# A change to a kernel

A Trainium2 kernel in raw Bass. Each change is traced through the code before it is run; then its result is given, and at the end why.

## The inputs

The reference program's inputs, by name, type and shape:

~~~text
x: float32 [32, 128, 128]
ctx_1024: float32 [32, 120, 128]
fside_BxSxS2_0: float32 [32, 128, 120]
mask_BxSxS2_ik1: int32 [32, 128, 120]
mask_1x1xSxS2_bk1: bool [1, 1, 128, 120]
g_xattn: float32 [2]
g_ffn: float32 [2]
L0_xattn_wq_k: float32 [128, 128]
L0_xattn_wq_b: float32 [128]
L0_xattn_wk_k: float32 [128, 128]
L0_xattn_wk_b: float32 [128]
L0_xattn_wv_k: float32 [128, 128]
L0_xattn_wv_b: float32 [128]
L0_xattn_wo_k: float32 [128, 128]
L0_xattn_wo_b: float32 [128]
L0_ffn_Wg: float32 [128, 8]
L0_ffn_W1: float32 [8, 128, 512]
L0_ffn_b1: float32 [8, 512]
L0_ffn_W2: float32 [8, 512, 128]
L0_ffn_b2: float32 [8, 128]
L1_xattn_w_q: float32 [128, 128]
L1_xattn_b_q: float32 [128]
L1_xattn_w_k: float32 [128, 128]
L1_xattn_b_k: float32 [128]
L1_xattn_w_v: float32 [128, 128]
L1_xattn_b_v: float32 [128]
L1_xattn_w_o: float32 [128, 128]
L1_xattn_b_o: float32 [128]
L1_ffn_Wg: float32 [8, 128]
L1_ffn_W1: float32 [8, 512, 128]
L1_ffn_b1: float32 [8, 512]
L1_ffn_Wo: float32 [128, 256]
L1_ffn_bo: float32 [128]
~~~

## The kernel

This version passes the check below. Parts that the changes do not touch are left out, as marked.

~~~python
from contextlib import ExitStack
import concourse.bass as bass
from concourse import mybir
B, S, S2, D = 32, 128, 120, 128
H = 16
DH = D // H
E = 8
HID0 = 512
HID1 = 256
TOPK = 2
TOKENS = B * S
CAP = -(-TOKENS * TOPK * 105 // (E * 100))
SLOTS = E * CAP
CB = 4
NCH = B // CB
CT = CB * S
CK = CB * S2
RING = 3
RING_Y = 8
# ... lines 20 to 25 left out
SCALE = 1.0 / float(DH) ** 0.5
NEG_ADD = -998244352.0
NEG_SET = -float(2 ** 100)
SKIP = float(2 ** 20)
ALU = mybir.AluOpType
ACT = mybir.ActivationFunctionType
F32 = mybir.dt.float32
F32R = mybir.dt.float32r
BF16 = mybir.dt.bfloat16
I32 = mybir.dt.int32
U32 = mybir.dt.uint32
# ... lines 37 to 50 stand in the diff
R_UP, R_SG, R_GA, R_ACC = 3, 3, 4, 3
UNITS = B * PAIRS_E
class Waits:
    def __init__(self, eng):
        self.eng, self.stood = eng, {}
    def wait_ge(self, sem, value):
        if value > self.stood.get(sem.name, 0):
            self.stood[sem.name] = value
            self.eng.wait_ge(sem, value)
# ... lines 60 to 73 stand in the diff
OUT = dict(project=1, add=2)
def after_slot(j):
    return out_slot(j) + OUT["add"] + 1
SLOTS_MAIN = out_slot(NCH - 1) + 1
SLOTS_ALL = after_slot(NCH - 1) + POST["send"] + CB * TOPK + 1
def step_count(n, k):
    return n * ROUTE_STEPS + k if n < NCH else NCH * ROUTE_STEPS + (n - NCH) * WEIGH_STEPS + k
def flamingo(nc, t, out, scratch):
    top = ExitStack()
    def sem(name):
        return top.enter_context(nc.semaphore(name))
    def sems(name, n):
        return [sem(f"{name}{k}_") for k in range(n)]
    def sb(stack, name, shape, dt=F32):
        return stack.enter_context(nc.sbuf_tensor(name, shape, dt))
# ... lines 89 to 98 left out
    tg_f = sb(top, "tanh_g_ffn", [S, 2])
# ... lines 100 to 106 left out
    xn = sb(top, "xn_rows", [S, 3, CB, D])
    xnT = sb(top, "xn_T", [D, 2, CT])
    stats = sb(top, "ln_stats", [S, 2, CB, 6])
    mv = sb(top, "ln_mean_var", [S, 2, CB, 2])
    rs = sb(top, "ln_rstd", [S, 2, 6, CB])
    slot_w = sb(top, "slot_weight", [S, TOPK, B])
    slot_put = sb(top, "slot_put", [S, TOPK, B], I32)
    slot_get = sb(top, "slot_get", [S, TOPK, B], I32)
    ps = top.enter_context(nc.psum_tensor("psum", [128, 8, 512], F32))
# ... lines 116 to 127 left out
    ixf = sb(top, "r_index_f", [S, TOPK, CB])
    oh = sb(top, "r_onehot", [S, TOPK, CB, E])
    oh_b = sb(top, "r_onehot_sum", [S, CB, E], BF16)
    run_b = sb(top, "r_running", [S, E], BF16)
    run_f = sb(top, "r_running_f", [S, E])
    tot_f = sb(top, "r_chunk_total", [S, E])
    prod = sb(top, "r_prod", [S, TOPK, CB, E])
    pos = sb(top, "r_pos", [S, TOPK, CB])
    keep = sb(top, "r_keep", [S, TOPK, CB])
    dest = sb(top, "r_dest", [S, TOPK, CB])
    tmp = sb(top, "r_tmp", [S, TOPK, CB])
    gate_e = sb(top, "r_gate", [S, 3, CB])
    class Attention:
        def __init__(self, stack, l):
# ... lines 142 to 149 left out
            self.expS = buf("exp", [S, RING_E, 4, S2])
# ... lines 151 to 171 left out
    feed = ExitStack()
    got = sb(feed, "got_rows", [128, RING_Y, TOPK, D])
    xTs = sb(feed, "xn_T_out", [D, CT])
    xT1 = sb(feed, "xn_T1", [D, 2, CT])
    vw = sb(feed, "w1_T", [D, E, 2 * HID1])
    vlast = sb(feed, "w1_last", [D, 2, 2 * HID1])
    vo = sb(feed, "wo_T", [128, 2, D])
    not_last = sb(feed, "not_last", [D, 1])
    vbo = sb(feed, "bo_rows1", [S, D])
# ... lines 181 to 186 stand in the diff
    k_flat = kop[:].rearrange("p a b c d -> p (a b c d)")
    def laid(flat, dt, lo, n, width):
        return flat.bitcast(dt)[:, lo:lo + n * width].rearrange("p (s n) -> p s n", s=n)
    sg, ga, acc = (laid(q_flat, F32, lo * CT, n, CT) for lo, n in ((0, R_SG), (R_SG, R_GA), (R_SG + R_GA, R_ACC)))
    total, gT = (laid(k_flat, F32, lo * CT, 2, HID1) for lo in (2 * E + 4, 2 * E + 5))
    atts = (att0, att1)
    q_dram, k_dram = (scratch[n] for n in ("q", "k"))
    S_BANKS, T_BANKS, BANK_AV = (0, 1, 2), (3, 4), 5
# ... lines 195 to 197 left out
    ld_first, ld_w, ld_rows = sem("ld_first"), sem("ld_w"), sems("ld_rows", 2)
    const, kop_zero, spread0 = sem("const"), sem("kop_zero"), sem("spread0")
    spare_in = sem("spare_rows")
    cols_done, tanh_done, bo_done, run0 = sem("cols"), sem("tanh"), sem("bo"), sem("r_run0")
    ln_stats, ln_aggr, ln_pow, ln_rstd = sems("ln_stats", 2), sems("ln_aggr", 2), sems("ln_pow", 2), sems("ln_rstd", 2)
    ln_norm, ln_T, ln_Tout = sems("ln_norm", 2), sems("ln_T", 2), sems("ln_Tout", 2)
    mm_q, q_proj, q_part, q_left, q_out, q_in = sem("mm_q"), sem("q_proj"), sem("q_part"), sem("q_left"), sem("q_out"), sems("q_in", RING)
    mm_k, k_proj, k_part, k_left, k_out, k_in = sem("mm_k"), sem("k_proj"), sem("k_part"), sem("k_left"), sem("k_out"), sems("k_in", RING)
    x_bias, mm_v, v_done = sem("x_bias"), sem("mm_v"), sem("v_rows")
    mask_in, neg_done, group_in = sem("mask"), sem("neg"), sems("group", 2)
    score, row_max, exp_done, turned, taken_v, taken_a = sem("score"), sem("row_max"), sem("exp"), sem("exp_turned"), sem("exp_T_v"), sem("exp_T_a")
    inverse, inv_spread, inv_T, inv_rows, v_spread, av, o_T, mm_o, x_new = sem("inverse"), sem("spread_inv"), sem("inv_T"), sem("inv_rows"), sem("spread_v"), sem("av"), sem("o_T"), sem("out_project"), sem("x_new")
# ... lines 210 to 216 stand in the diff
    f_turn, f_gT, f_out, f_x, out_sem = sem("f_turn"), sem("f_gT"), sem("f_out"), sem("f_x"), sem("out")
    def wait_rows(on, c):
        if c == 0:
            on.wait_ge(ld_first, 96)
        else:
            on.wait_ge(ld_rows[min(c, 2) - 1], 32)
    def wait_x(on, l, c):
        if l == 0:
            wait_rows(on, c)
        else:
            on.wait_ge(combine, 2 * CB * (c + 1))
# ... lines 228 to 231 left out
    def group_rows(n):
        full_, part_ = divmod(JOBS[n][2], 128)
        return full_, part_
    def wait_taken(on, G):
        if G < 0:
            return
        l, (u, r) = G // (4 * B), divmod(G % (4 * B), 4)
# ... lines 239 to 249 left out
    def of_unit(w):
        i, p = divmod(w, PAIRS_E)
        c, b = divmod(i, CB)
        return i, c, b, p
    def row_behind(w, lag, at):
        i, p = divmod(w, PAIRS_E)
        return i - lag if p == at and 0 <= i - lag < B else None
    def tensor_program(pe):
        on = Waits(pe)
# ... lines 259 to 268 left out
        def turn_rows(who, n):
            bank = misc(("T", who, n), ln_Tout[who], n + 1)
            on.wait_ge(ld_first, 96)
            on.wait_ge(ln_norm[who], CB * (n + 1))
            for b in range(CB):
                ins = pe.transpose(bank[:, b * S:(b + 1) * S], xn[:, ln_slot(who, n), b, :], ident[:, :])
            ins.then_inc(ln_T[who], 1)
# ... lines 276 to 279 left out
        def project_k(C):
            l, c = divmod(C, NCH)
# ... lines 282 to 285 left out
        def project_v(C):
            l, c = divmod(C, NCH)
# ... lines 288 to 290 left out
            for b in range(CB):
                ins = pe.matmul(bank[0:S2, b * D:(b + 1) * D], ctxT[:, (c * CB + b) * S2:(c * CB + b + 1) * S2], wv[:, l, :], start=True, stop=True)
            ins.then_inc(mm_v, 1)
        def scores(l, i, r):
            U, (c, b) = l * B + i, divmod(i, CB)
# ... lines 296 to 302 left out
            pe.matmul(bank, ident_b, atts[l].neg[:, k, bb:bb + 1, :].broadcast_to([S, 4, S2]), start=True, stop=False)
            for u in range(2):
                pt = 2 * r + u
                ins = pe.matmul(bank[:, 2 * u:2 * u + 2, :], qop[:, C % RING, pt, b * S:(b + 1) * S],
                                kop[:, C % RING, pt, :, b * S2:(b + 1) * S2], start=False, stop=(u == 1))
            ins.then_inc(score, 1)
        def turn_exps(l, i, r):
            G = 4 * (l * B + i) + r
            on.wait_ge(exp_done, G + 1)
            wait_taken(on, G - 2)
            for u in range(4):
                ins = pe.transpose(ps[0:S2, T_BANKS[G % 2], u * S:(u + 1) * S], atts[l].expS[:, G % RING_E, u, :], ident[:, :])
            ins.then_inc(turned, 1)
        def weighted_sums(l, i):
# ... lines 317 to 322 left out
            for g in range(4):
                for j in range(4):
                    h, rows = 4 * j + g, slice(32 * j, 32 * j + 32)
                    ins = pe.matmul(sums[rows], vx[:, k2, h * 32:(h + 1) * 32], atts[l].expT[:, k2, h, :], start=(g == 0), stop=(g == 3), skip_group_check=True)
            ins.then_inc(av, 1)
# ... lines 328 to 332 left out
        def out_project(l, c):
# ... lines 334 to 336 left out
            for b in range(CB):
                ins = pe.matmul(bank[:, b * D:(b + 1) * D], atts[l].oT[:, (CB * c + b) % RING_O, :], wo[:, l, :], start=True, stop=True)
            ins.then_inc(mm_o, 1)
        def gate_logits(n):
            bank = misc(("gate", n), rt, step_count(n, 1))
            on.wait_ge(ln_Tout[1], n + 1)
            for b in range(CB):
                ins = pe.matmul(bank[:, b * E:(b + 1) * E], xnT[:, 1, b * S:(b + 1) * S], wg[:, n // NCH, :], start=True, stop=True)
            ins.then_inc(mm_gate, 1)
        def ranks(n):
            bank = misc(("rank", n), rt, step_count(n, 10))
            on.wait_ge(run0, 2)
            on.wait_ge(rt, step_count(n, 8))
            for b in range(CB):
                srcs = [(tri_b, oh_b[:, b, :])] + [(ones_b, oh_b[:, j, :]) for j in range(b)] + [(ones_b, run_b[:, :])]
                for s_, (lhs, rhs) in enumerate(srcs):
                    ins = pe.matmul(bank[:, b * E:(b + 1) * E], lhs, rhs, start=(s_ == 0), stop=(s_ == len(srcs) - 1))
            ins.then_inc(mm_rank, 1)
        def behind(l, s):
            for P in range(1, NCH + 2):
                o, at = s - start_slot(P), prep_at(P)
                if o == at["k_project"] and (l == 0 or 1 < P < NCH):
                    project_k(l * NCH + P)
                if o == at["turn"] and P < NCH:
                    turn_rows(0, l * NCH + P)
                if o == at["q_project"] and P < NCH:
                    project_q(l * NCH + P)
            for j in range(NCH):
# ... lines 365 to 367 left out
                if o == POST["turn"]:
                    turn_rows(1, n)
                if o == POST["gate"]:
                    gate_logits(n)
                if o == POST["ranks"] and l == 0:
                    ranks(n)
        def attention(l):
# ... lines 375 to 380 left out
            for s in range(SLOTS_MAIN):
                i, r = divmod(s, 4)
                if i < B:
                    scores(l, i, r)
                if 0 <= s - LAG_TURN < 4 * B:
                    turn_exps(l, *divmod(s - LAG_TURN, 4))
                if (s - LAG_ROWS) % 4 == 0 and 0 <= s - LAG_ROWS < 4 * B:
                    turn_inverse(l, (s - LAG_ROWS) // 4)
                if (s - LAG_SUM) % 4 == 0 and 0 <= s - LAG_SUM < 4 * B:
                    weighted_sums(l, (s - LAG_SUM) // 4)
# ... lines 391 to 393 left out
        def e_turn(n):
# ... lines 395 to 397 left out
            for s_ in range(-(-w // 128)):
                r_ = min(128, w - 128 * s_)
                ins = pe.transpose(bank[:, s_ * 128:s_ * 128 + r_], xe[0:r_, n % 3, s_, :], ident[0:r_, 0:r_])
            ins.then_inc(e_T, 1)
        def e_ups(n):
# ... lines 403 to 406 left out
            for q in range(NC0):
                bank, wc = ps[:, H_BANKS[q], 0:w], slice(q * 128, (q + 1) * 128)
# ... lines 409 to 412 left out
        def e_downs(n):
# ... lines 414 to 417 left out
            for s_ in range(-(-w // 128)):
                r_ = min(128, w - 128 * s_)
                for q in range(NC0):
                    ins = pe.matmul(bank[0:r_, s_ * D:(s_ + 1) * D], hT[:, n % 2, q, s_ * 128:s_ * 128 + r_], w2[:, e_, q, :],
                                    start=(q == 0), stop=(q == NC0 - 1))
            ins.then_inc(e_down, 1)
# ... lines 424 to 436 left out
        def ups1(w):
            i, c, b, p = of_unit(w)
            rows = slice(b * S, (b + 1) * S)
# ... lines 440 to 454 left out
        def turn1(i):
            bank = misc(("turn", i), f_gT, i + 1)
            on.wait_ge(f_total, i + 1)
            for hc in range(2):
                ins = pe.transpose(bank[:, hc * S:(hc + 1) * S], total[:, i % 2, hc * 128:(hc + 1) * 128], ident[:, :])
            ins.then_inc(f_turn, 1)
        def down1(i):
# ... lines 462 to 464 left out
            for hc in range(2):
                ins = pe.matmul(bank[:, 0:D], gT[:, i % 2, hc * S:(hc + 1) * S], vo[:, hc, :], start=(hc == 0), stop=(hc == 1))
            ins.then_inc(f_out, 1)
# ... lines 468 to 485 left out
    def scalar_program(act):
        on = Waits(act)
        def take_turned(who, n):
# ... lines 489 to 493 left out
            if who and n >= NCH:
                on.wait_ge(not_last_done, 1)
                on.wait_ge(xT_out, 16 * (n - NCH))
                act.activation(xTs[:, :], ps[:, bank_of[("T", who, n)], :], ACT.Identity, bias=ident[:, D - 1:D], scale=not_last[:, 0:1]).then_inc(f_xT, 1)
            act.copy(xnT[:, who, :], ps[:, bank_of[("T", who, n)], :]).then_inc(ln_Tout[who], 1)
        def take_projected(k, C):
# ... lines 500 to 504 left out
            act.activation(f, ps[:, bank_of[("k" if k else "q", C)], 0:CK if k else CT], ACT.Identity, bias=cols[:, 2 * l + k:2 * l + k + 1],
# ... lines 506 to 511 left out
        def make_gates():
            on.wait_ge(ld_w, 128)
            act.activation(tg_x[:, :], g_in[:, 0:2], ACT.Tanh).then_inc(tanh_done, 1)
            act.activation(tg_f[:, :], g_in[:, 2:4], ACT.Tanh).then_inc(tanh_done, 1)
        def exps(l, i, r):
            U = l * B + i
            G = 4 * U + r
            on.wait_ge(row_max, G + 1)
            on.wait_ge(turned, G - RING_E + 1)
            on.wait_ge(inverse, U - 1)
            for u in range(4):
                h = 4 * r + u
                ins = act.activation(atts[l].expS[:, G % RING_E, u, :], ps[:, S_BANKS[G % 3], u * S2:(u + 1) * S2], ACT.Exp,
                                     bias=atts[l].shift[:, i % 2, h:h + 1], accum_out=atts[l].den[:, i % 2, h:h + 1])
            ins.then_inc(exp_done, 1)
        def take_exps(l, i, r):
            U = l * B + i
            on.wait_ge(turned, 4 * U + r + 1)
            on.wait_ge(av, U - 1)
            act.copy(atts[l].expT[:, i % 2, 4 * r:4 * r + 4, :], ps[0:S2, T_BANKS[(4 * U + r) % 2], :].rearrange("p (h q) -> p h q", h=4)).then_inc(taken_a, 1)
# ... lines 532 to 536 left out
        def early(l, s):
            if (s - LAG_ROWS) % 4 == 1 and 0 < s - LAG_ROWS < 4 * B:
                take_inverse(l, (s - LAG_ROWS) // 4)
            for P in range(1, NCH + 2):
                o, C, at = s - start_slot(P), l * NCH + P, prep_at(P)
                if (l == 0 or 1 < P < NCH) and o == at["k_take"]:
                    take_projected(1, C)
                if P < NCH and o == at["turned"]:
                    take_turned(0, C)
                if P < NCH and o == at["q_take"]:
                    take_projected(0, C)
            for j in range(NCH):
                if s - after_slot(j) == POST["turned"]:
                    take_turned(1, l * NCH + j)
        def behind(l, s):
            for P in range(1, NCH + 2):
                o, C, at = s - start_slot(P), l * NCH + P, prep_at(P)
                if (l == 0 or 1 < P < NCH) and o == at["k_part0"]:
                    part0(1, C)
                if P < NCH and o == at["q_part0"]:
                    part0(0, C)
            for j in range(NCH):
                o, n = s - after_slot(j), l * NCH + j
                if l == 0 and o == POST["exp"]:
                    on.wait_ge(rt, step_count(n, 7))
                    act.activation(gate_e[:, 1, :], gate_e[:, 0, :], ACT.Exp).then_inc(r_exp, 1)
                if l == 1 and o == POST["exp"]:
                    on.wait_ge(rt, step_count(n, 8))
                    act.activation(cw[:, 1], cw[:, 0], ACT.Exp).then_inc(c_exp, 1)
                    act.activation(csum[:, 1, :], csum[:, 0, :], ACT.Exp).then_inc(c_exp, 1)
        def attention(l):
            if l == 0:
                take_projected(1, 0)
                part0(1, 0)
            take_turned(0, l * NCH)
            if l == 0:
                make_gates()
            take_projected(0, l * NCH)
            part0(0, l * NCH)
# ... lines 576 to 585 stand in the diff
            on.wait_ge(e_T, n + 1)
            on.wait_ge(e_up, NC0 * (n - 1))
            act.copy(xeh[:, n % 2, 0:w], ps[:, TURN_BANKS[n % 2], 0:w]).then_inc(e_T_high, 1)
        def e_gelus(n):
            e_, a, w = JOBS[n]
            on.wait_ge(ld_w2, 32)
            on.wait_ge(e_down, n - 1)
            for q in range(NC0):
                on.wait_ge(e_up, NC0 * n + q + 1)
                act.activation(hT[:, n % 2, q, 0:w], ps[:, H_BANKS[q], 0:w], ACT.Gelu_apprx_tanh, bias=b1[:, e_, q:q + 1]).then_inc(e_gelu, 1)
# ... lines 596 to 610 left out
        def expert1(w):
# ... lines 612 to 627 left out
            if i_turn is not None:
                on.wait_ge(f_turn, i_turn + 1)
                on.wait_ge(f_out, i_turn - 1)
                act.copy(gT[:, i_turn % 2, :], ps[:, bank_of[("turn", i_turn)], 0:2 * S]).then_inc(f_gT, 1)
# ... lines 632 to 643 left out
    def vector_program(dve):
        on = Waits(dve)
        def stat_rows(who, n, l, c):
            st, m_v = stats[:, who], mv[:, who]
            if who == 0:
                wait_x(on, l, c)
            else:
                on.wait_ge(x_new, l * NCH + c + 1)
            on.wait_ge(ln_aggr[who], CB * n)
# ... lines 653 to 672 stand in the diff
            on.wait_ge(v_spread, CB * (C - 1))
            dve.tensor_tensor(v_rows[:, C % 2], ps[0:S2, bank_of[("v", C)], :].rearrange("p (b d) -> p b d", b=CB),
                              bv[0:S2, l:l + 1, :].broadcast_to([S2, CB, D]), ALU.add).then_inc(v_done, 1)
        def maxima(l, i, r):
            U = l * B + i
            G = 4 * U + r
            on.wait_ge(score, G + 1)
# ... lines 680 to 682 left out
        def take_exps(l, i, r):
            U, (c, b) = l * B + i, divmod(i, CB)
            dst, src = atts[l].expT[:, i % 2, 4 * r:4 * r + 4, :], ps[0:S2, T_BANKS[(4 * U + r) % 2], :].rearrange("p (h q) -> p h q", h=4)
            on.wait_ge(turned, 4 * U + r + 1)
            on.wait_ge(av, U - 1)
            if l == 0:
                on.wait_ge(group_in[c % 2], 16 * (c // 2 + 1))
                dve.tensor_tensor(dst, src, att0.gT[:, c % 2, b:b + 1, :].broadcast_to([S2, 4, S]), ALU.mult).then_inc(taken_v, 1)
            else:
                dve.tensor_copy(dst, src).then_inc(taken_v, 1)
# ... lines 693 to 697 left out
        def scale(l, i):
# ... lines 699 to 702 left out
            dve.tensor_tensor(atts[l].oT[:, i % RING_O, :], ps[:, BANK_AV, 0:S], atts[l].rden[:, i % 2, :], ALU.mult).then_inc(o_T, 1)
        def add_out(l, c):
            C = l * NCH + c
            xs = x[:, c * CB:(c + 1) * CB, :]
            on.wait_ge(mm_o, C + 1)
            on.wait_ge(x_bias, CB * (C + 1))
            dve.scalar_tensor_tensor(xs, ps[:, bank_of[("o", C)], :].rearrange("p (b d) -> p b d", b=CB), tg_x[:, l:l + 1], xs, ALU.mult, ALU.add).then_inc(x_new, 1)
        def take_logits(n):
            on.wait_ge(mm_gate, n + 1)
            on.wait_ge(rt, step_count(n, 0))
            dve.tensor_copy(lg[:], ps[:, bank_of[("gate", n)], 0:CB * E].rearrange("p (b e) -> p b e", b=CB)).then_inc(rt, 1)
        def top_two(n):
            on.wait_ge(rt, step_count(n, 1))
            for b in range(CB):
                ins = dve.max(mx8[:, b, :], lg[:, b, :])
            ins.then_inc(rt, 1)
            on.wait_ge(rt, step_count(n, 2))
            for b in range(CB):
                ins = dve.max_index(ix8[:, b, :], mx8[:, b, :], lg[:, b, :])
            ins.then_inc(rt, 1)
        def one_hot(n):
            on.wait_ge(rt, step_count(n, 3))
            dve.tensor_copy(ixf[:], ix8[:, :, 0:TOPK].rearrange("p b k -> p k b")).then_inc(rt, 1)
            on.wait_ge(rt, step_count(n, 4))
            on.wait_ge(ld_w, 128)
            for j in range(TOPK):
                dve.tensor_tensor(oh[:, j], iota8[:].rearrange("p (o e) -> p o e", o=1).broadcast_to([S, CB, E]),
                                  ixf[:, j, :].rearrange("p (b o) -> p b o", o=1).broadcast_to([S, CB, E]), ALU.is_equal).then_inc(rt, 1)
        def choose_sum(n):
            dve.tensor_tensor(gate_e[:, 0, :], mx8[:, :, 1], mx8[:, :, 0], ALU.subtract).then_inc(rt, 1)
            on.wait_ge(rt, step_count(n, 6))
            dve.tensor_tensor(oh_b[:], oh[:, 0], oh[:, 1], ALU.add).then_inc(rt, 1)
        def take_ranks(n):
            on.wait_ge(mm_rank, n + 1)
            for j in range(TOPK):
                dve.tensor_tensor(prod[:, j], oh[:, j], ps[:, bank_of[("rank", n)], 0:CB * E].rearrange("p (b e) -> p b e", b=CB), ALU.mult).then_inc(rt, 1)
        def positions(n):
            on.wait_ge(rt, step_count(n, 10))
            dve.tensor_reduce(pos[:], prod[:], AX_X, ALU.add).then_inc(rt, 1)
            dve.tensor_reduce(tot_f[:], oh_b[:].rearrange("p b e -> p e b"), AX_X, ALU.add).then_inc(rt, 1)
            on.wait_ge(r_exp, n + 1)
            dve.tensor_scalar(gate_e[:, 2, :], gate_e[:, 1, :], 1.0, None, ALU.add).then_inc(rt, 1)
            on.wait_ge(rt, step_count(n, 11))
            dve.tensor_scalar(keep[:], pos[:], float(CAP), None, ALU.is_lt).then_inc(rt, 1)
            dve.scalar_tensor_tensor(dest[:], ixf[:], float(CAP), pos[:], ALU.mult, ALU.add).then_inc(rt, 1)
            on.wait_ge(rt, step_count(n, 12))
# ... lines 749 to 770 stand in the diff
            on.wait_ge(rt, step_count(n, 0))
            dve.tensor_tensor(csum[:, 0, :], mx8[:, :, 1], mx8[:, :, 0], ALU.subtract).then_inc(rt, 1)
        def combination(c):
            n = NCH + c
            second = csum[:, 1, :].rearrange("p (b o) -> p b o", o=1).broadcast_to([S, CB, E])
            inverse = csum[:, 3, :].rearrange("p (b o) -> p b o", o=1).broadcast_to([S, CB, E])
            on.wait_ge(c_exp, 2 * c + 2)
            dve.tensor_reduce(csum[:, 2, :], cw[:, 1], AX_X, ALU.add).then_inc(rt, 1)
            on.wait_ge(rt, step_count(n, 9))
            dve.scalar_tensor_tensor(csum[:, 2, :], csum[:, 2, :], EPS_GATE, csum[:, 1, :], ALU.mult, ALU.add).then_inc(rt, 1)
            on.wait_ge(rt, step_count(n, 10))
            dve.tensor_scalar(csum[:, 2, :], csum[:, 2, :], 1.0, None, ALU.add).then_inc(rt, 1)
            on.wait_ge(rt, step_count(n, 11))
            dve.reciprocal(csum[:, 3, :], csum[:, 2, :]).then_inc(rt, 1)
            dve.tensor_tensor(cw[:, 2], oh[:, 1], second, ALU.mult).then_inc(rt, 1)
            on.wait_ge(rt, step_count(n, 13))
# ... lines 787 to 802 stand in the diff
            on.wait_ge(combine, 2 * i + 1)
            dve.scalar_tensor_tensor(x[:, i, :], got[:, i % RING_Y, 1, :], slot_w[:, 1, i:i + 1], x[:, i, :], ALU.mult, ALU.add).then_inc(combine, 1)
        def early(l, s):
            if 0 < s < 16 * NCH and s % 16 == 13 and s // 16 + 1 < NCH:
                take_v(l * NCH + s // 16 + 1)
            for c in range(NCH):
                if s - out_slot(c) == OUT["add"]:
                    add_out(l, c)
                if s - after_slot(c) == POST["logits"]:
                    take_logits(l * NCH + c)
                if l == 0 and s - after_slot(c) == POST["take_ranks"]:
                    take_ranks(c)
        def behind(l, s):
            for P in range(1, NCH):
                o, C, at = s - start_slot(P), l * NCH + P, prep_at(P)
                if l == 1 and P == 2 and -5 <= o < -1:
                    add_y(CB * P + o + 5)
                if l == 1 and P > 2 and o in (-8, -6, -4, -2):
# ... lines 821 to 834 stand in the diff
                    one_hot(n)
                    if l == 0:
                        choose_sum(n)
                    else:
                        top_exponents(j)
# ... lines 840 to 852 stand in the diff
                early(l, s)
                if i < B:
                    maxima(l, i, r)
                if (s - LAG_INV) % 4 == 0 and 0 <= s - LAG_INV < 4 * B:
                    invert(l, (s - LAG_INV) // 4)
                if 0 <= s - LAG_TURN < 4 * B and (l == 0 or (s - LAG_TURN) % 4 < 3):
                    take_exps(l, *divmod(s - LAG_TURN, 4))
                if (s - LAG_O) % 4 == 0 and 0 <= s - LAG_O < 4 * B:
                    scale(l, (s - LAG_O) // 4)
                behind(l, s)
        def split_low0(e_):
# ... lines 864 to 867 left out
            dve.tensor_tensor(w1l[:, e_ % 2], w1[:, e_], w1h[:, e_ % 2].bitcast(F32), ALU.subtract).then_inc(e_w, 1)
        def e_low(n):
            w = JOBS[n][2]
            on.wait_ge(e_T_high, n + 1)
            dve.tensor_tensor(xel[:, n % 2, 0:w], ps[:, TURN_BANKS[n % 2], 0:w], xeh[:, n % 2, 0:w].bitcast(F32), ALU.subtract).then_inc(e_T_low, 1)
        def e_take(n):
# ... lines 874 to 878 left out
            ins = dve.tensor_tensor(yb[:, n % 3, 0:full_, :], y3[:, 0:full_, :], b2[:, e_:e_ + 1, :].broadcast_to([128, full_, D]), ALU.add)
            if part_:
                ins = dve.tensor_tensor(yb[0:part_, n % 3, full_, :], y3[0:part_, full_, :], b2[0:part_, e_, :], ALU.add)
            ins.then_inc(e_y, 1)
# ... lines 883 to 894 left out
        def low_weights(e_):
            on.wait_ge(f_wh, e_ + 1)
            dve.tensor_tensor(vl[:, e_, :], vw[:, e_, :], vh[:, e_, :].bitcast(F32), ALU.subtract).then_inc(f_wl, 1)
        def low_rows(c):
            on.wait_ge(f_xh, c + 1)
            dve.tensor_tensor(xl[:, c % 2, :], xT1[:, c % 2, :], xh[:, c % 2, :].bitcast(F32), ALU.subtract).then_inc(f_xl, 1)
        def take_out(i):
            on.wait_ge(f_out, i + 1)
            on.wait_ge(rt, step_count(NCH + i // CB, WEIGH_STEPS))
            dve.scalar_tensor_tensor(x[:, i, :], ps[:, bank_of[("down", i)], 0:D], tg_f[:, 1:2], x[:, i, :], ALU.mult, ALU.add).then_inc(f_x, 1)
        def expert1(w):
# ... lines 906 to 915 left out
            if w < UNITS:
                on.wait_ge(f_sig, w + 1)
                on.wait_ge(rt, step_count(NCH + c, 15))
# ... lines 919 to 925 left out
                for k in range(2):
                    half = slice(k * HID1, (k + 1) * HID1)
                    dve.scalar_tensor_tensor(dst[:, half], ps[:, 2 * (w % R_UP) + k, 0:HID1], comb[:, c, b, 2 * p + k:2 * p + k + 1],
                                             sg[:, w % R_SG, half], ALU.mult, ALU.mult).then_inc(f_gated, 1)
            i_down = row_behind(w, 2, 1)
            if i_down is not None:
                take_out(i_down)
        on.wait_ge(ld_first, 96)
        for j in (0, 2):
            dve.tensor_scalar(cols[:, j:j + 1], cols[:, j:j + 1], SCALE, None, ALU.mult).then_inc(cols_done, 1)
# ... lines 936 to 942 stand in the diff
        on.wait_ge(ld_w, 128)
        take_v(0)
        attention(0)
        for s in range(SLOTS_MAIN, SLOTS_ALL):
            early(0, s)
            behind(0, s)
        experts0()
        on.wait_ge(ld_bo1, 16)
        dve.tensor_scalar(vbo[:], vbo[:], tg_f[:, 1:2], None, ALU.mult).then_inc(vbo_done, 1)
        dve.tensor_scalar(not_last[:], ident[:, D - 1:D], -1.0, 1.0, ALU.mult, ALU.add).then_inc(not_last_done, 1)
# ... lines 953 to 959 stand in the diff
        for s in range(SLOTS_MAIN, SLOTS_ALL):
            early(1, s)
            behind(1, s)
            expert1(s - SLOTS_MAIN)
        for w in range(SLOTS_ALL - SLOTS_MAIN, UNITS + 2 * PAIRS_E):
            expert1(w)
    def gpsimd_program(pool):
        on = Waits(pool)
        def clear_ring(r):
            pool.memset(kop[:, r].rearrange("p a b c -> p (a b c)").bitcast(U32), 0).then_inc(kop_zero, 1)
        def powers(who, n):
            r_s, m_v = rs[:, who], mv[:, who]
            on.wait_ge(const, 1)
            on.wait_ge(ln_aggr[who], CB * (n + 1))
            on.wait_ge(ln_norm[who], CB * n)
# ... lines 975 to 980 stand in the diff
            if who == 0:
                on.wait_ge(ln_T[0], n)
            elif n < NCH:
                on.wait_ge(scatter[n % 2], 128 * (n // 2))
            else:
# ... lines 986 to 992 stand in the diff
            on.wait_ge(v_done, l * NCH + c + 1)
            on.wait_ge(spread0, 1)
            on.wait_ge(av, U - 1)
            pool.tensor_copy(bass.AP(dst.tensor, dst.offset, [list(dst.ap[0]), [128, 4], [40, 4], [1, DH]]), v.rearrange("p (j g d) -> p j g d", j=4, g=4)).then_inc(v_spread, 1)
        def spread_inverse(l, i):
            U = l * B + i
            on.wait_ge(inverse, U + 1)
            on.wait_ge(inv_T, U - 1)
            pool.tensor_copy(atts[l].invs[:, i % 2], atts[l].inv[:, i % 2, :].rearrange("p (h o) -> p h o", o=1).broadcast_to([S, H, DH])).then_inc(inv_spread, 1)
        def left0(k, C):
            f, p, dram_out, part, left = split_of(k, C)
            on.wait_ge(part, 2 * C + 1)
            pool.tensor_tensor(f, f, p[:, 0, :], ALU.subtract).then_inc(left, 1)
# ... lines 1006 to 1009 left out
        def left1(k, C):
            f, p, dram_out, part, left = split_of(k, C)
            on.wait_ge(part, 2 * C + 2)
            pool.tensor_tensor(p[:, 2, :], f, p[:, 1, :], ALU.subtract).then_inc(left, 1)
        def add_bias(C):
            l, c = divmod(C, NCH)
            on.wait_ge(ln_norm[0], CB * (C + 1))
            on.wait_ge(bo_done, 2)
            for b in range(CB):
                pool.tensor_tensor(x[:, c * CB + b, :], x[:, c * CB + b, :], bo[:, l, :], ALU.add).then_inc(x_bias, 1)
        def masks(c):
            on.wait_ge(mask_in, 16 * (c + 1))
            on.wait_ge(score, 16 * (c - 1))
            pool.tensor_scalar(att0.neg[:, c % 2], att0.m_in[:], -NEG_ADD, NEG_ADD, ALU.mult, ALU.add).then_inc(neg_done, 1)
# ... lines 1024 to 1035 stand in the diff
            on.wait_ge(combine, 2 * (i - RING_Y) + 2)
            pool.indirect_dma_start(got[:, i % RING_Y, j, :], None, scratch["y"][:, :], bass.IndirectOffsetOnAxis(slot_get[:, j, i:i + 1], 0),
                                    bounds_check=SLOTS - 1, oob_is_err=True).then_inc(gather[i % RING_Y], 16)
        def behind(l, s):
            for P in range(1, NCH + 2):
                o, C, at = s - start_slot(P), l * NCH + P, prep_at(P)
                if l == 1 and 2 < P < NCH and -16 <= o < -8:
                    bring(CB * P + (o + 16) // 2, o % 2)
                if l == 0 or 1 < P < NCH:
                    if o == at["k_left0"]:
                        left0(1, C)
                    if o == at["k_part1"]:
                        part1(1, C)
                    if o == at["k_left1"]:
                        left1(1, C)
                if P < NCH:
                    if o == at["power"]:
                        powers(0, C)
                    if o == at["norm"]:
                        normalise_rows(0, C, P)
                    if o == at["q_left0"]:
                        left0(0, C)
                    if o == at["q_part1"]:
                        part1(0, C)
                    if o == at["q_left1"]:
                        left1(0, C)
                    if o == at["bias"]:
# ... lines 1063 to 1065 left out
            if l == 0 and s == 0:
                clear_ring(2)
            if l == 0 and s % 16 == 12 and s // 16 + 1 < NCH:
                masks(s // 16 + 1)
            for j in range(NCH):
                o = s - after_slot(j)
                if o == POST["power"]:
# ... lines 1073 to 1078 stand in the diff
            for s in range(SLOTS_MAIN):
                i, r = divmod(s, 4)
                if r == 1 and i < B:
                    spread_v(l, i)
                if (s - LAG_INV) % 4 == 0 and 0 <= s - LAG_INV < 4 * B:
                    spread_inverse(l, (s - LAG_INV) // 4)
                behind(l, s)
        def less_last(e_):
            on.wait_ge(ld_f1, 32)
            on.wait_ge(ld_last[e_ % 2], 16 * (e_ // 2 + 1))
            pool.tensor_tensor(vw[:, e_, :], vw[:, e_, :], vlast[:, e_ % 2, :], ALU.subtract).then_inc(f_less, 1)
        def expert1(w):
# ... lines 1091 to 1093 left out
            if p > 0:
# ... lines 1095 to 1097 left out
                pool.tensor_tensor(acc[:, i % R_ACC, :], acc[:, i % R_ACC, :], ga[:, m % R_GA, :], ALU.add).then_inc(f_sum, 1)
            if p == PAIRS_E - 1:
                on.wait_ge(f_sum, (PAIRS_E - 1) * (i + 1))
                on.wait_ge(f_turn, i - 1)
                pool.tensor_tensor(total[:, i % 2, :], acc[:, i % R_ACC, 0:HID1], acc[:, i % R_ACC, HID1:2 * HID1], ALU.add).then_inc(f_total, 1)
# ... lines 1103 to 1141 left out
    def sync_program(sp):
        on = Waits(sp)
# ... lines 1144 to 1150 left out
        def part_out(k, C, slot, part, count, same):
# ... lines 1152 to 1154 left out
            src = p[:, part:part + 1, :].broadcast_to([D, count, width]) if same else p[:, part:part + count, :]
            if C >= NCH:
                on.wait_ge((k_in if k else q_in)[(C - NCH) % RING], 32 * ((C - NCH) // RING + 1))
            sp.dma_start((k_dram if k else q_dram)[c][:, slot:slot + count, :], src).then_inc(dram_out, 16)
        def parts_out(k, C, p):
# ... lines 1160 to 1164 left out
            slot, part, count, same = (((0, 0, 3, True), (3, 1, 2, True), (5, 2, 1, True)) if k else
                                       ((5, 0, 1, False), (3, 0, 2, False), (0, 0, 3, False)))[p]
            part_out(k, C, slot, part, count, same)
# ... lines 1168 to 1185 left out
        def load_masks(c):
            sl = slice(c * CB, (c + 1) * CB)
            on.wait_ge(neg_done, c)
            sp.dma_start(att0.m_in[:], t["mask0"][:, sl, :]).then_inc(mask_in, 16)
# ... lines 1190 to 1192 left out
        def zero_slots(k):
            flat = scratch["xe"].rearrange("n d -> (n d)")
            at = k * 128 * 1024
            w = min(1024, (SLOTS * D - at) // 128)
            sp.dma_start(flat[at:at + w * 128].rearrange("(p n) -> p n", p=128), t["zero_rows"][:, 0:w]).then_inc(zeroed, 16)
# ... lines 1198 to 1211 left out
        def behind(l, s):
            for c in range(NCH):
                if l == 1 and s - after_slot(c) == POST["turned"] + 1:
# ... lines 1215 to 1219 left out
            if l == 0 and s >= 16 and s - 16 < -(-SLOTS // 1024):
                zero_slots(s - 16)
            for P in range(1, NCH + 2):
                o, C, at = s - start_slot(P), l * NCH + P, prep_at(P)
                with_k, with_q = l == 0 or 1 < P < NCH, P < NCH
                if with_k and o in at["k_out"]:
                    parts_out(1, C, at["k_out"].index(o))
                if with_q and o in at["q_out"]:
                    parts_out(0, C, at["q_out"].index(o))
                if with_q and o == at["q_fetch"]:
                    fetch_q(C)
                if with_k and o == at["k_fetch"]:
# ... lines 1232 to 1244 left out
        def expert1(w):
            c, at = divmod(w, PAIRS_E * CB)
            if at == 8 and c + 2 < NCH:
                fetch_xT(c + 2)
            if at == 12 and c > 0:
# ... lines 1250 to 1312 left out
        sp.dma_start(vbo[:], t["f1_bo"].partition_broadcast(S)).then_inc(ld_bo1, 16)
# ... lines 1314 to 1332 left out
    feed.close()
    top.close()
def kernel(**inputs):
# ... lines 1336 to 1377 left out
    scratch = {
        "q": nc.dram_tensor("scratch_q", (NCH, D, 6, CT), BF16, kind="Internal").ap(),
        "k": nc.dram_tensor("scratch_k", (NCH, D, 6, CK), BF16, kind="Internal").ap(),
        "xe": nc.dram_tensor("scratch_xe", (SLOTS, D), F32, kind="Internal").ap(),
        "xT": nc.dram_tensor("scratch_xT", (NCH, D, CT), F32, kind="Internal").ap(),
        "y": nc.dram_tensor("scratch_y", (SLOTS, D), F32, kind="Internal").ap(),
# ... lines 1384 to 1387 left out
~~~

## The check

Each version is built for the chip and then run in the instruction-level simulator with its race detector on. The run must end, and the outputs must be finite and agree with the reference within bounds. A version can fail by a data race, a semaphore race, a deadlock, NaN or inf, wrong values, a read of memory that it has not written, or a refusal by the build. The simulator fills memory that was never written with NaN and refuses most reads of bytes that still belong to an earlier tile.

## Change 1, to the kernel above

~~~diff
--- before.py
+++ after.py
@@ -37,14 +37,14 @@
 U8 = mybir.dt.uint8
 AX_X = mybir.AxisListType.X
 RING_O = 8
-RING_E = 3
+RING_E = 4
 NC0 = HID0 // 128
 GW = 3 * 128
 GROUPS = [(a, min(GW, CAP - a)) for a in range(0, CAP, GW)]
 NG = len(GROUPS)
 JOBS = [(e, a, w) for e in range(E) for a, w in GROUPS]
 NJ = len(JOBS)
-LAG_TURN, LAG_INV, LAG_ROWS, LAG_SUM, LAG_O = 2, 5, 7, 8, 9
+LAG_TURN, LAG_INV, LAG_ROWS, LAG_SUM, LAG_O = 3, 6, 8, 9, 10
 ROUTE_STEPS = 25
 WEIGH_STEPS = 17
 PAIRS_E = E // 2
@@ -60,14 +60,14 @@
 def start_slot(P):
     return {1: 0, 2: 5}.get(P, 16 * (P - 2))
 NEAR = dict(k_project=0, k_take=1, k_part0=1, k_left0=1, k_part1=2, k_left1=2, k_out=(1, 2, 3), k_fetch=12,
-            stat=0, power=1, rstd=2, norm=3, turn=4, turned=5, bias=8,
+            stat=0, power=1, norm=3, turn=4, turned=5, bias=8,
             q_project=5, q_take=6, q_part0=6, q_left0=6, q_part1=7, q_left1=7, q_out=(6, 7, 8), q_fetch=12)
 FAR = dict(k_project=0, k_take=1, k_part0=2, k_left0=3, k_part1=3, k_left1=4, k_out=(5, 7, 9), k_fetch=16,
-           stat=0, power=2, rstd=4, norm=6, turn=10, turned=11, bias=10,
+           stat=0, power=2, norm=5, turn=10, turned=11, bias=10,
            q_project=14, q_take=15, q_part0=16, q_left0=17, q_part1=17, q_left1=18, q_out=(19, 21, 23), q_fetch=26)
 def prep_at(P):
     return NEAR if P == 1 else FAR
-POST = dict(stat=0, power=2, rstd=4, norm=6, turn=10, turned=11, gate=14, logits=15, top=16, one_hot=17, exp=18,
+POST = dict(stat=0, power=2, norm=5, turn=10, turned=11, gate=14, logits=15, top=16, one_hot=17, exp=18,
             ranks=21, take_ranks=22, positions=23, slots=24, send=26, weigh=22, add_bo=23)
 def out_slot(c):
     return 4 * (CB * c + CB - 1) + LAG_O
@@ -181,6 +181,7 @@
     comb = sb(feed, "comb", [S, NCH, CB, E])
     cw = sb(feed, "comb_work", [S, 4, CB, E])
     csum = sb(feed, "comb_sum", [S, 4, CB])
+    bo_part = sb(feed, "bo_part", [S, CB, D])
     with ExitStack() as mem:
         att1 = Attention(mem, 1)
     q_flat = qop[:].rearrange("p a b c -> p (a b c)")
@@ -210,7 +211,7 @@
     mm_gate, mm_rank, rt, r_exp, zeroed, scatter = sem("gate_mm"), sem("rank_mm"), sem("r_step"), sem("r_exp"), sem("zero_slots"), sems("scatter", 2)
     ld_w2, ld_e, e_in, e_T, e_T_high, e_T_low = sem("ld_w2"), sems("ld_e", 2), sems("xe_in", 3), sem("e_T"), sem("e_T_high"), sem("e_T_low")
     e_w, e_up, e_gelu, e_down, e_y, y_out = sem("e_w"), sem("e_up"), sem("e_gelu"), sem("e_down"), sem("e_y"), sems("y_out", 3)
-    gather, combine, ld_bo1, vbo_done = sems("gather", RING_Y), sem("combine"), sem("ld_bo1"), sem("f_bo")
+    gather, combine, ld_bo1, vbo_done, bo_part_done = sems("gather", RING_Y), sem("combine"), sem("ld_bo1"), sem("f_bo"), sem("bo_part")
     c_exp, f_xT, xT_out, xT_in, ld_last, f_less, ld_b1 = sem("c_exp"), sem("f_xT"), sem("xT_out"), sems("xT_in", 2), sems("ld_last", 2), sem("f_less"), sem("ld_b1")
     ld_f1, not_last_done, f_wh, f_wl, f_xh, f_xl = sem("ld_f1"), sem("not_last"), sem("f_wh"), sem("f_wl"), sem("f_xh"), sem("f_xl")
     f_up, f_sig, f_gated, f_sum, f_total = sem("f_up"), sem("f_sig"), sem("f_gated"), sem("f_sum"), sem("f_total")
@@ -576,10 +577,10 @@
             for s in range(SLOTS_MAIN):
                 i, r = divmod(s, 4)
                 early(l, s)
+                if l == 1 and r == (LAG_TURN + 3) % 4 and 0 <= s - LAG_TURN < 4 * B:
+                    take_exps(l, *divmod(s - LAG_TURN, 4))
                 if i < B:
                     exps(l, i, r)
-                if l == 1 and r == (LAG_TURN + 3) % 4 and 0 <= s - LAG_TURN < 4 * B:
-                    take_exps(l, *divmod(s - LAG_TURN, 4))
                 behind(l, s)
         def e_high(n):
             w = JOBS[n][2]
@@ -653,20 +654,9 @@
             for b in range(CB):
                 dve.bn_stats(st[:, b, :], x[:, c * CB + b, :]).then_inc(ln_stats[who], 1)
             on.wait_ge(ln_stats[who], CB * (n + 1))
-            on.wait_ge(ln_rstd[who], 4 * n)
+            on.wait_ge(ln_norm[who], CB * n)
             for b in range(CB):
                 dve.bn_aggr(m_v[:, b, :], st[:, b, :]).then_inc(ln_aggr[who], 1)
-        def rstd(who, n):
-            r_s, m_v = rs[:, who], mv[:, who]
-            y, t_, r, m_r = (r_s[:, j, :] for j in range(4))
-            on.wait_ge(ln_pow[who], 2 * n + 2)
-            dve.tensor_tensor(t_, y, y, ALU.mult).then_inc(ln_rstd[who], 1)
-            on.wait_ge(ln_rstd[who], 4 * n + 1)
-            dve.scalar_tensor_tensor(t_, r_s[:, 4, :], -0.5, t_, ALU.mult, ALU.mult).then_inc(ln_rstd[who], 1)
-            on.wait_ge(ln_rstd[who], 4 * n + 2)
-            dve.scalar_tensor_tensor(r, t_, 1.5, y, ALU.add, ALU.mult).then_inc(ln_rstd[who], 1)
-            on.wait_ge(ln_rstd[who], 4 * n + 3)
-            dve.scalar_tensor_tensor(m_r, m_v[:, :, 0], -1.0, r, ALU.mult, ALU.mult).then_inc(ln_rstd[who], 1)
         def take_v(C):
             l = C // NCH
             on.wait_ge(mm_v, C + 1)
@@ -749,22 +739,6 @@
             dve.tensor_tensor(run_f[:], run_f[:], tot_f[:], ALU.add).then_inc(rt, 1)
             on.wait_ge(rt, step_count(n, 13))
             dve.reciprocal(gate_e[:, 0, :], gate_e[:, 2, :]).then_inc(rt, 1)
-        def slots(n):
-            sl = slice(n * CB, (n + 1) * CB)
-            on.wait_ge(rt, step_count(n, 15))
-            dve.tensor_scalar(slot_get[:, :, sl], dest[:], float(SLOTS - 1), None, ALU.min).then_inc(rt, 1)
-            dve.tensor_scalar(tmp[:], keep[:], -SKIP, SKIP, ALU.mult, ALU.add).then_inc(rt, 1)
-            on.wait_ge(rt, step_count(n, 16))
-            dve.tensor_copy(run_b[:], run_f[:]).then_inc(rt, 1)
-            on.wait_ge(rt, step_count(n, 17))
-            dve.tensor_tensor(gate_e[:, 1, :], gate_e[:, 1, :], gate_e[:, 0, :], ALU.mult).then_inc(rt, 1)
-            on.wait_ge(rt, step_count(n, 19))
-            dve.tensor_tensor(slot_put[:, :, sl], dest[:], tmp[:], ALU.add).then_inc(rt, 1)
-            on.wait_ge(rt, step_count(n, 22))
-            dve.tensor_scalar(tmp[:], keep[:], tg_f[:, 0:1], None, ALU.mult).then_inc(rt, 1)
-            on.wait_ge(rt, step_count(n, 23))
-            for j in range(TOPK):
-                dve.tensor_tensor(slot_w[:, j, sl], gate_e[:, j, :], tmp[:, j, :], ALU.mult).then_inc(rt, 1)
         def top_exponents(c):
             n = NCH + c
             dve.tensor_tensor(cw[:, 0], lg[:], mx8[:, :, 0:1].broadcast_to([S, CB, E]), ALU.subtract).then_inc(rt, 1)
@@ -787,16 +761,8 @@
             dve.tensor_tensor(cw[:, 3], cw[:, 2], oh[:, 0], ALU.add).then_inc(rt, 1)
             on.wait_ge(rt, step_count(n, 14))
             dve.tensor_tensor(comb[:, c], cw[:, 3], inverse, ALU.mult).then_inc(rt, 1)
-        def add_bo(c):
-            n = NCH + c
             on.wait_ge(rt, step_count(n, 15))
             dve.tensor_reduce(csum[:, 0, :], comb[:, c], AX_X, ALU.add).then_inc(rt, 1)
-            on.wait_ge(rt, step_count(n, 16))
-            on.wait_ge(ln_norm[1], CB * (n + 1))
-            on.wait_ge(vbo_done, 1)
-            for b in range(CB):
-                ins = dve.scalar_tensor_tensor(x[:, c * CB + b, :], vbo[:], csum[:, 0, b:b + 1], x[:, c * CB + b, :], ALU.mult, ALU.add)
-            ins.then_inc(rt, 1)
         def add_y(i):
             on.wait_ge(gather[i % RING_Y], 32 * (i // RING_Y + 1))
             dve.scalar_tensor_tensor(x[:, i, :], got[:, i % RING_Y, 0, :], slot_w[:, 0, i:i + 1], x[:, i, :], ALU.mult, ALU.add).then_inc(combine, 1)
@@ -821,14 +787,10 @@
                     add_y(CB * P + (o + 8) // 2)
                 if o == at["stat"]:
                     stat_rows(0, C, l, P)
-                if o == at["rstd"]:
-                    rstd(0, C)
             for j in range(NCH):
                 o, n = s - after_slot(j), l * NCH + j
                 if o == POST["stat"]:
                     stat_rows(1, n, l, j)
-                if o == POST["rstd"]:
-                    rstd(1, n)
                 if o == POST["top"]:
                     top_two(n)
                 if o == POST["one_hot"]:
@@ -840,13 +802,9 @@
                 if l == 0:
                     if o == POST["positions"]:
                         positions(n)
-                    if o == POST["slots"]:
-                        slots(n)
                 else:
                     if o == POST["weigh"]:
                         combination(j)
-                    if o == POST["add_bo"]:
-                        add_bo(j)
         def attention(l):
             for s in range(SLOTS_MAIN):
                 i, r = divmod(s, 4)
@@ -936,7 +894,6 @@
         dve.memset(run_b[:], 0.0).then_inc(run0, 1)
         dve.memset(run_f[:], 0.0).then_inc(run0, 1)
         stat_rows(0, 0, 0, 0)
-        rstd(0, 0)
         on.wait_ge(tanh_done, 2)
         for l in range(2):
             dve.tensor_scalar(bo[:, l, :], bo[:, l, :], tg_x[:, l:l + 1], None, ALU.mult).then_inc(bo_done, 1)
@@ -953,7 +910,6 @@
         for i in range(CB):
             add_y(i)
         stat_rows(0, NCH, 1, 0)
-        rstd(0, NCH)
         for i in range(CB, 2 * CB):
             add_y(i)
         attention(1)
@@ -975,6 +931,15 @@
             pool.tensor_scalar(r_s[:, 4, :], m_v[:, :, 1], EPS_LN, None, ALU.add).then_inc(ln_pow[who], 1)
             on.wait_ge(ln_pow[who], 2 * n + 1)
             pool.tensor_tensor(r_s[:, 0, :], r_s[:, 4, :], half_c[:, :], ALU.pow).then_inc(ln_pow[who], 1)
+            y, t_, r = (r_s[:, j, :] for j in range(3))
+            on.wait_ge(ln_pow[who], 2 * n + 2)
+            pool.tensor_tensor(t_, y, y, ALU.mult).then_inc(ln_rstd[who], 1)
+            on.wait_ge(ln_rstd[who], 4 * n + 1)
+            pool.tensor_tensor(t_, r_s[:, 4, :], t_, ALU.mult).then_inc(ln_rstd[who], 1)
+            on.wait_ge(ln_rstd[who], 4 * n + 2)
+            pool.tensor_scalar(t_, t_, -0.5, 1.5, ALU.mult, ALU.add).then_inc(ln_rstd[who], 1)
+            on.wait_ge(ln_rstd[who], 4 * n + 3)
+            pool.tensor_tensor(r, t_, y, ALU.mult).then_inc(ln_rstd[who], 1)
         def normalise_rows(who, n, c):
             slot, r_s = ln_slot(who, n), rs[:, who]
             on.wait_ge(ln_rstd[who], 4 * (n + 1))
@@ -986,7 +951,7 @@
                 on.wait_ge(scatter[n % 2], 128 * (NCH // 2))
                 on.wait_ge(ln_T[1], n - 1)
             for b in range(CB):
-                pool.tensor_scalar(xn[:, slot, b, :], x[:, c * CB + b, :], r_s[:, 2, b:b + 1], r_s[:, 3, b:b + 1], ALU.mult, ALU.add).then_inc(ln_norm[who], 1)
+                pool.tensor_scalar(xn[:, slot, b, :], x[:, c * CB + b, :], mv[:, who, b, 0:1], r_s[:, 2, b:b + 1], ALU.subtract, ALU.mult).then_inc(ln_norm[who], 1)
         def spread_v(l, i):
             U, (c, b) = l * B + i, divmod(i, CB)
             dst, v = vx[:, i % 2, :], v_rows[:, c % 2, b, :]
@@ -1024,12 +989,40 @@
         def one_mask():
             on.wait_ge(mask_in, 16 * (NCH + 1))
             pool.tensor_scalar(att1.neg[:, 0, 0, :], att1.m_in[:], NEG_SET, None, ALU.mult).then_inc(neg_done, 1)
+        def slots(n):
+            sl = slice(n * CB, (n + 1) * CB)
+            on.wait_ge(rt, step_count(n, 15))
+            pool.tensor_scalar(slot_get[:, :, sl], dest[:], float(SLOTS - 1), None, ALU.min).then_inc(rt, 1)
+            pool.tensor_scalar(tmp[:], keep[:], -SKIP, SKIP, ALU.mult, ALU.add).then_inc(rt, 1)
+            on.wait_ge(rt, step_count(n, 16))
+            pool.tensor_copy(run_b[:], run_f[:]).then_inc(rt, 1)
+            on.wait_ge(rt, step_count(n, 17))
+            pool.tensor_tensor(gate_e[:, 1, :], gate_e[:, 1, :], gate_e[:, 0, :], ALU.mult).then_inc(rt, 1)
+            on.wait_ge(rt, step_count(n, 19))
+            pool.tensor_tensor(tmp[:], dest[:], tmp[:], ALU.add).then_inc(rt, 1)
+            on.wait_ge(rt, step_count(n, 20))
+            pool.tensor_copy(slot_put[:, :, sl], tmp[:]).then_inc(rt, 1)
+            on.wait_ge(rt, step_count(n, 21))
+            pool.tensor_scalar(tmp[:], keep[:], tg_f[:, 0:1], None, ALU.mult).then_inc(rt, 1)
+            on.wait_ge(rt, step_count(n, 23))
+            for j in range(TOPK):
+                pool.tensor_tensor(slot_w[:, j, sl], gate_e[:, j, :], tmp[:, j, :], ALU.mult).then_inc(rt, 1)
         def send(c, m):
             b, j = divmod(m, TOPK)
             on.wait_ge(rt, step_count(c, 22))
             on.wait_ge(zeroed, 16 * -(-SLOTS // 1024))
             pool.indirect_dma_start(scratch["xe"][:, :], bass.IndirectOffsetOnAxis(slot_put[:, j, c * CB + b:c * CB + b + 1], 0),
                                     xn[:, ln_slot(1, c), b, :], None, bounds_check=SLOTS - 1, oob_is_err=False).then_inc(scatter[c % 2], 16)
+        def add_bo(c):
+            n = NCH + c
+            on.wait_ge(rt, step_count(n, 16))
+            on.wait_ge(ln_norm[1], CB * (n + 1))
+            on.wait_ge(vbo_done, 1)
+            xs = x[:, c * CB:(c + 1) * CB, :]
+            pool.tensor_tensor(bo_part[:], vbo[:].rearrange("p (o d) -> p o d", o=1).broadcast_to([S, CB, D]),
+                               csum[:, 0, :].rearrange("p (b o) -> p b o", o=1).broadcast_to([S, CB, D]), ALU.mult).then_inc(bo_part_done, 1)
+            on.wait_ge(bo_part_done, c + 1)
+            pool.tensor_tensor(xs, xs, bo_part[:], ALU.add).then_inc(rt, 1)
         def bring(i, j):
             wait_y_out(on, NJ)
             on.wait_ge(rt, step_count(NCH - 1, ROUTE_STEPS))
@@ -1073,6 +1066,10 @@
                     powers(1, l * NCH + j)
                 if o == POST["norm"]:
                     normalise_rows(1, l * NCH + j, j)
+                if l == 0 and o == POST["slots"]:
+                    slots(j)
+                if l == 1 and o == POST["add_bo"]:
+                    add_bo(j)
                 if l == 0 and 0 <= o - POST["send"] < CB * TOPK:
                     send(j, o - POST["send"])
         def attention(l):
~~~

### Trace

Step 1. Hunks, in order.
- `RING_E` 3→4 (`expS`); lags TURN, INV, ROWS, SUM and O each one later; `ROUTE_STEPS = 25` and `WEIGH_STEPS = 17` stay.
- NEAR, FAR and POST lose `rstd`; `norm` moves to 5 in FAR and POST.
- New buffer `bo_part` [S, CB, D] and semaphore `bo_part_done`.
- ScalarE: `take_exps` goes ahead of `exps` for l = 1.
- DVE: `stat_rows` waits on `ln_norm`; `rstd`, `slots` and `add_bo` leave; the `csum` reduce joins `combination`.
- Pool: `powers` gains four steps on `ln_rstd`; `normalise_rows` uses mean and r; `slots` and `add_bo` arrive, with calls.

Step 2. Lags. Is there a cycle? In ScalarE slot s, `take_exps` handles group s-3, needing `turned`. PE issues that turn in slot s after `scores(s)`, and it needs `exp_done` for group s-3, issued three slots earlier. `exps` waits `turned >= G - 3`, so the turn of group G-4, from PE slot G-1, suffices. `r == (LAG_TURN + 3) % 4` gives r = 2, so s-3 ≡ 3 mod 4, the group that DVE's `< 3` test leaves out. `inverse >= U - 1` needs unit U-2, inverted at slot 4U-2. `av >= U - 1` for the take at 4U+3 needs the sums at PE slot 4U+1. No cycle in the printed lines; the waits inside `scores` and `weighted_sums` are left out.

Step 3. Space. `expS` grows by 4·120·4 = 1920 bytes per partition in each Attention, and `bo_part` takes 4·128·4 = 2048. The total cannot be formed from the printed lines.

Step 4. Layer norm. `ln_pow` 2n+1 and 2n+2 precede the four Pool steps; `ln_rstd` 4n+1 to 4n+3 separate them; `normalise_rows` waits 4(n+1). The value is (1.5 - 0.5·v·y²)·y, as before. The mean `mv[:, who, b, 0:1]` is read until `ln_norm` moves, and `bn_aggr` now waits `ln_norm >= CB * n`. The old wait on `ln_rstd` would not have covered that read; the new one does. Both scalars are fp32 [P, 1] operands, and no operand is in PSUM. This closes.

Step 5. `combination` and `add_bo`. For l = 1 the steps count 1 logits, 2-3 top two, 4-6 one hot, 7-8 exponents, 9 reduce, 10, 11, 12 reciprocal, 13 `cw[:, 2]`, 14 `cw[:, 3]`, 15 `comb`, 16 `csum[:, 0]`. Pool then waits 16 and makes 17, which equals `WEIGH_STEPS`. DVE has no unfinished increment at 16, so the handoff has one meeting point. `bo_part` is written, then read behind `bo_part_done >= c + 1`. Closed, relative to a correct base count.

Step 6. `slots`: what does `rt` count for n = 0? `take_logits` makes 1; `top_two` 2 and 3; `one_hot` 4, 5, 6; `choose_sum` 7, 8; `take_ranks` 9, 10; `positions` makes pos 11, tot 12, gate 13, keep 14, dest 15, then `run_f` 16 and reciprocal 17. The old DVE `slots` added slot_get 18, tmp 19, run_b 20, gate 21, slot_put 22, tmp 23 and two slot_w 24, 25, matching the constant.

Step 7. Is 16 still tied to `run_f` on Pool? Pool passes `on.wait_ge(rt, step_count(n, 15))` when dest is done, while DVE's `run_f[:] + tot_f[:]` and `dve.reciprocal(gate_e[:, 0, :], ...)` may still be in flight. Pool then issues slot_get and tmp, each with `.then_inc(rt, 1)`. From 15, slot_get alone gives 16 and tmp gives 17. So `on.wait_ge(rt, step_count(n, 16))`, meant for DVE's add, can be met by Pool's own increment, and `run_b` copies `run_f` unordered with its write. Wait 17 has the same flaw for the reciprocal read by the `gate_e[:, 1, :]` product.

Step 8. Does another Pool wait close it? For j = 0, `after_slot(0)` is 22 + 2 + 1 = 25, so DVE issues positions in slot 48 and Pool issues slots in slot 49. In Pool slot 49, `spread_v(0, 12)` waits `av >= 11`, the sums of unit 10, whose DVE takes end in slot 46. `left0(0, 4)` (P = 4, o = 17) waits on ScalarE's part from slot 48, which follows `exps` on `row_max` of group 48; DVE issues that maximum before the slot's `behind`. None of these follows the last two steps of positions, so nothing closes it.

Step 9. The count itself. The new body has slot_get, tmp, run_b, gate, tmp add, slot_put copy, tmp, and two slot_w: nine increments, not eight. The add into `tmp` and the copy into `slot_put` each increment. Chunk 0 ends at 26, while chunk 1 starts from `step_count(1, 0)` = 25. `take_logits(1)` may pass at 25 with one slot_w pending, and `top_two(1)` waits 26, which the last slot_w reaches without the new logits copy. The slip grows by one per chunk, to 8 after the last.

Step 10. Inner waits. With all 17 DVE steps in, `run_b` is 20, gate 21, the tmp add 22, slot_put 23 and the third tmp 24. Wait 20 before the slot_put copy does not cover the tmp add (22), wait 21 does not cover slot_put's read of `tmp` before it is overwritten, and wait 23 does not cover tmp (24) before slot_w. On Pool a core takes its own 16 partitions in turn, so these elementwise pairs may come out right on the chip; the finding does not rest on them. `send` waits 22, but Pool has already stood at 23 by then, which is slot_put once all DVE steps are in.

Step 11. Ranking. Met first is chunk 0's wait 16, where two engines increment one semaphore with no order between them, so the same value can mean different completions; the unordered `run_f` read is its consequence and makes a data race the nearest alternative. The extra ninth increment is certain on every schedule but is met from chunk 1 on, and is again a wait met by the wrong increment. Wrong values would come only if the detector passed these over. The forecast is a semaphore race on `rt`.

Verdict before the run: it fails with a semaphore race (chance of passing: 3 in 100).

### Result

The version failed with a semaphore race.

~~~text
SemaphoreRace: Pool (I-12833) waits for semaphore $166 r_step >= 16, which can be met by DVE (I-9658) (incremented it to 16) and also by Pool (I-12830) (incremented it to 18), Pool (I-12831) (incremented it to 19): on hardware the wait may pass after either.
~~~

## Trying a fix

Steps 7, 9 and 10 found it: Pool's wait for `r_step >= 16` wants DVE's `run_f` add, but Pool's own `slot_get` and `tmp` increments, put at 18 and 19 in the message, may meet it. Pool must stand at 17 first, with nine increments counted and inner waits renumbered.

~~~diff
--- before.py
+++ after.py
@@ -46,5 +46,5 @@
 NJ = len(JOBS)
 LAG_TURN, LAG_INV, LAG_ROWS, LAG_SUM, LAG_O = 3, 6, 8, 9, 10
-ROUTE_STEPS = 25
+ROUTE_STEPS = 26
 WEIGH_STEPS = 17
 PAIRS_E = E // 2
@@ -992,23 +992,21 @@
         def slots(n):
             sl = slice(n * CB, (n + 1) * CB)
-            on.wait_ge(rt, step_count(n, 15))
+            on.wait_ge(rt, step_count(n, 17))
             pool.tensor_scalar(slot_get[:, :, sl], dest[:], float(SLOTS - 1), None, ALU.min).then_inc(rt, 1)
             pool.tensor_scalar(tmp[:], keep[:], -SKIP, SKIP, ALU.mult, ALU.add).then_inc(rt, 1)
-            on.wait_ge(rt, step_count(n, 16))
             pool.tensor_copy(run_b[:], run_f[:]).then_inc(rt, 1)
-            on.wait_ge(rt, step_count(n, 17))
             pool.tensor_tensor(gate_e[:, 1, :], gate_e[:, 1, :], gate_e[:, 0, :], ALU.mult).then_inc(rt, 1)
             on.wait_ge(rt, step_count(n, 19))
             pool.tensor_tensor(tmp[:], dest[:], tmp[:], ALU.add).then_inc(rt, 1)
-            on.wait_ge(rt, step_count(n, 20))
+            on.wait_ge(rt, step_count(n, 22))
             pool.tensor_copy(slot_put[:, :, sl], tmp[:]).then_inc(rt, 1)
-            on.wait_ge(rt, step_count(n, 21))
+            on.wait_ge(rt, step_count(n, 23))
             pool.tensor_scalar(tmp[:], keep[:], tg_f[:, 0:1], None, ALU.mult).then_inc(rt, 1)
-            on.wait_ge(rt, step_count(n, 23))
+            on.wait_ge(rt, step_count(n, 24))
             for j in range(TOPK):
                 pool.tensor_tensor(slot_w[:, j, sl], gate_e[:, j, :], tmp[:, j, :], ALU.mult).then_inc(rt, 1)
         def send(c, m):
             b, j = divmod(m, TOPK)
-            on.wait_ge(rt, step_count(c, 22))
+            on.wait_ge(rt, step_count(c, 23))
             on.wait_ge(zeroed, 16 * -(-SLOTS // 1024))
             pool.indirect_dma_start(scratch["xe"][:, :], bass.IndirectOffsetOnAxis(slot_put[:, j, c * CB + b:c * CB + b + 1], 0),
~~~

After 17 all DVE steps of the chunk are in, so only Pool increments `rt`, from 18 to 26, and `take_logits` of the next chunk starts at exactly 26. Each inner wait now names its producer. No buffer grows. A left-out line with a literal 25, or a second fault from the lag, layer norm or `add_bo` hunks hidden behind the first message, remains the risk; the printed waits of those hunks close. Chance of passing: 82 in 100.

The patched version passed the check.

The run confirms that the patched version passes, so no literal 25 of the kind that the forecast feared in left-out lines did harm in that run; it was not run on a chip. The patch cures the fault. It gives up the overlap of Pool's `slot_get` and first `tmp` with DVE's `run_f` add and reciprocal. No hunk was tested alone, so the renumbered inner waits and the 23 in `send` are not proven separately.

## Why change 1 failed

The rule that decides the case comes from the message: where every increment adds 1, as on `rt` here, one that a wait for at least a count does not count must be ordered after the wait, or after the increments that the wait counts.

In the kernel before the change DVE did all of these steps, so one engine, in its queue's order, made every increment of `rt` from `positions` to the end of `slots`.

A chip could be harmed: the Trainium skill's page "Trainium Architecture — The Big Picture" says that the engines run in parallel and synchronise only through semaphores, so `run_b` could copy an unfinished `run_f`. The failing version was not run on a chip.

The trace in hindsight. The forecast before the run was right. Steps 6 and 7 decided it and hold. Step 8 rests partly on left-out lines; the message bears out that nothing ordered the pair. The second fault, of step 9, nine increments against `ROUTE_STEPS = 25`, was in the failing version too, but the message does not report it; the patched version lacks it, with 26. Step 10's early inner waits are gone as well: 22, 23 and 24 now cover the tmp add, the `slot_put` copy and the third `tmp`. Step 3 left the space total open; the failing version was built and simulated, which settles it.

To carry over. When steps move to another engine but keep incrementing a shared counting semaphore, check for each wait that the new engine's increments which it does not count come after the wait or after the increments that it counts, and recount the steps per round against the constant. Letting the new engine wait, before its first increment, for all that the old one still owes is one sufficient way to order the two engines, and it is the way taken here.
